# A change to a kernel

A Trainium2 kernel in raw Bass. Each change is traced through the code before it is run; then its result is given, and at the end why.

## The inputs

From the reference program:

~~~python
kernel_name = 'mk_conv_preact_d2_conv_nchw64_c0c82d'
~~~

The reference program's inputs, by name, type and shape:

~~~text
x: float32 [4, 64, 512, 512]
L0_conv_w: float32 [1, 1, 3]
L1_conv_dl1_w1: float32 [16, 16]
L1_conv_dl1_b1: float32 [16]
L1_conv_dl1_w2: float32 [144, 16]
L1_conv_dl1_b2: float32 [144]
L1_conv_dl2_w1: float32 [16, 16]
L1_conv_dl2_b1: float32 [16]
L1_conv_dl2_w2: float32 [400, 16]
L1_conv_dl2_b2: float32 [400]
L1_conv_fs_hid_w: float32 [144, 48]
L1_conv_fs_hid_b: float32 [144]
L1_conv_fs_dw_w: float32 [144, 3, 3]
L1_conv_fs_dw_b: float32 [144]
L1_conv_fs_ln_w: float32 [48]
L1_conv_fs_ln_b: float32 [48]
L1_conv_fs_out_w: float32 [48, 48]
L1_conv_fs_out_b: float32 [48]
L1_conv_last_w: float32 [64, 64]
L1_conv_last_b: float32 [64]
~~~

## The kernel

This version passes the check below. Parts that the changes do not touch are left out, as marked.

~~~python
from contextlib import ExitStack
import numpy as np
import concourse.bass as bass
from concourse import mybir
F32 = mybir.dt.float32
F16 = mybir.dt.float16
ALU = mybir.AluOpType
ACT = mybir.ActivationFunctionType
AX = mybir.AxisListType.X
C = 64
NL = 16
NF = C - NL
PS = 8
WIN = PS + 2
NWIN = WIN * WIN
PX = PS * PS
NSPEC = 128
NG = 2 * NSPEC + PX
HID_SCALE = 64.0
SPEC_SCALE = 8.0
LO = 64
SETK = 9 + 25 + 2
# ... lines 23 to 25 left out
QKB = 8
VB = 16
def spectral_rows():
    rows = []
# ... lines 30 to 41 left out
def dft_tables():
    rows = spectral_rows()
    y, x = np.meshgrid(np.arange(PS), np.arange(PS), indexing="ij")
    E = np.zeros((10, NG, NWIN + 1))
    inverse = np.zeros((NSPEC, PX))
# ... lines 47 to 91 left out
def bands(H):
    out = []
    n = -(-H // LB_ROWS)
    for i in range(n):
        r0, r1 = i * H // n, (i + 1) * H // n
# ... lines 97 to 100 left out
def program(nc, t):
    x, out, scratch = t["x"], t["out"], t["local_scratch"]
    B, _, H, W = x.shape
    HW = H * W
    HH = H // 2
    NPR = H // PS
    PW = W // PS
    NPAIR = PW // 2
    SR = 8
    NST = HH // SR
    NCH = NPAIR // 8
    NS1 = PW // 4
    NQK, NV = NF // QKB, NF // VB
    HWID = W // 2
    NRG = PS * HWID // 512
    RPG = PS // NRG
    BANDS = bands(H)
    NB = len(BANDS)
    assert W == 512 and NPAIR % 8 == 0 and NST % 2 == 0 and NS1 == 16 and NRG == 4
    ctx = ExitStack()
    with ctx:
        def sb(name, shape, dt=F32):
            return ctx.enter_context(nc.sbuf_tensor(name, shape, dt))
        def sem(name):
            return ctx.enter_context(nc.semaphore(name))
        banks = ctx.enter_context(nc.psum_tensor("banks", [128, 8, 512], F32))
        K = {n: sb(n, list(t[n].shape)) for n in ("center", "chan_avg", "identity", "inverse")}
# ... lines 128 to 134 left out
        ln_w = sb("ln_w", [2 * NF, 1])
# ... lines 136 to 140 left out
        final_w = sb("final_w", [128, 2, C])
        G = [sb(f"G_{part}", [NWIN + 1, NF, NG], F16) for part in ("hi", "lo")]
# ... lines 143 to 147 left out
        eps_ln = sb("eps_ln", [128, 1])
        s_const = sem("constants_loaded")
        s_set = sem("constants_set")
        sp_passed = sem("sync_passed_its_waits")
        early = ctx.enter_context(ExitStack())
        K["diagonals"] = early.enter_context(nc.sbuf_tensor("diagonals", [128, 138], F32))
        local_k = early.enter_context(nc.sbuf_tensor("local_k", [128, B * NL + 1, SETK], F32))
        with ExitStack() as st:
            for n in ("pair_avg", "quad_avg", "from_prev", "from_next", "pick_half0", "pick_half1",
                      "pick_freq", "pick_out", "side0", "side1", "ones_row", "w_scale", "bias_scale", "spread"):
                K[n] = st.enter_context(nc.sbuf_tensor(n, list(t[n].shape), F32))
            def sb1(name, shape):
                return st.enter_context(nc.sbuf_tensor(name, shape, F32))
            def sem1(name):
                return st.enter_context(nc.semaphore(name))
# ... lines 163 to 179 left out
            KB = sb1("KB", [NL, B, SETK])
# ... lines 181 to 201 left out
            with nc.Block() as block:
                @block.sync
                def _(sp):
# ... lines 205 to 234 left out
                    with sp.Fori(0, B) as b:
                        with sp.Fori(0, NST // 2) as n2:
                            for par in range(2):
                                sp.wait_ge(stat_done, b * NST + n2 * 2 + par + 1)
                                sp.sem_inc(sp_passed, 1)
# ... lines 240 to 242 left out
                def _(pool):
                    nc.gpsimd.memset(final_w[:, :, :], 0.0).then_inc(s_set, 1)
                    nc.gpsimd.memset(eps_gn[:, :], EPS_GN).then_inc(s_set, 1)
                    nc.gpsimd.memset(eps_ln[:, :], EPS_LN).then_inc(s_set, 1)
# ... lines 247 to 251 left out
                def _(pe):
                    pe.wait_ge(s_const, NCONST[0])
                    for n in range(NG // 32):
# ... lines 255 to 257 left out
                        kind = min(n * 32 // NSPEC, 2)
                        for j in range(32):
                            last = nc.tensor.matmul(banks[0:NWIN + 1, j // 8, (j % 8) * NF:(j % 8 + 1) * NF],
                                                    ebuf[:, j * (NWIN + 1):(j + 1) * (NWIN + 1)],
                                                    dw_wb[:, kind * NF:(kind + 1) * NF], start=True, stop=True)
                        last.then_inc(table_mm, 1)
                    last = nc.tensor.matmul(banks[0:2 * NF, 6, 0:C], out_w2[:, :, :].rearrange("m s c -> m (s c)"),
                                            last_wT[:, 0, :], start=True, stop=True)
                    last = nc.tensor.matmul(banks[:, 6, 100:101], last_wT[:, :, :].rearrange("m s c -> m (s c)"),
                                            out_b[:, :], start=True, stop=True)
                    last.then_inc(prep_pe, 1)
# ... lines 269 to 302 left out
                    for q in range(9):
                        last = nc.tensor.matmul(banks[0:NL, 6, 16 + q * B:16 + (q + 1) * B], w2T[0][:, q, :],
                                                hid[0][:, :], start=True, stop=True)
                    last.then_inc(prep_pe, 1)
# ... lines 307 to 310 left out
                    for q in range(25):
                        last = nc.tensor.matmul(banks[0:NL, 7, 16 + q * B:16 + (q + 1) * B], w2T[1][:, q, :],
                                                hid[1][:, :], start=True, stop=True)
                    last.then_inc(prep_pe, 1)
                    pe.wait_ge(prep_dve, 12)
                    for c in range(NL):
                        last = nc.tensor.matmul(banks[:, c // 3 % 6, c % 3 * B * SETK:(c % 3 + 1) * B * SETK],
                                                K["spread"][:, c * 128:(c + 1) * 128],
                                                KB[:, :, :].rearrange("p b q -> p (b q)"), start=True, stop=True)
                    last.then_inc(prep_pe, 1)
                @block.scalar
                def _(act):
# ... lines 323 to 332 left out
                    nc.scalar.activation(V["g"][:, :], V["t2"][:, :], ACT.Sigmoid).then_inc(prep_act, 1)
                    act.wait_ge(prep_dve, 8)
                    nc.scalar.activation(V["r2"][:, :], V["i2"][:, :], ACT.Sqrt).then_inc(prep_act, 1)
# ... lines 336 to 342 left out
                def _(dve):
                    v = nc.vector
                    dve.sem_inc(stat_done, 2)
                    steps = [0]
                    def link(ins):
                        steps[0] += 1
                        ins.then_inc(prep_chain, 1)
                        dve.wait_ge(prep_chain, steps[0])
# ... lines 351 to 366 left out
                    with dve.Fori(0, B) as b:
                        with dve.Fori(0, NST // 2) as n2:
                            for par in range(2):
                                n = n2 * 2 + par
                                dve.wait_ge(x_in[par], 16 * (b * (NST // 2) + n2) + 16)
# ... lines 372 to 376 left out
                    for b in range(B):
                        last = v.bn_aggr(mv[:, b, :], stats[:, b, :, :].rearrange("p n s -> p (n s)"))
# ... lines 379 to 399 left out
                    link(v.tensor_scalar(V["t1"][:, :], banks[:, 4, 32:32 + B], gate_w[:, 0:1], None, ALU.mult))
                    link(v.scalar_tensor_tensor(V["t1"][:, :], V["s"][:, :], gate_w[:, 1:2], V["t1"][:, :],
                                                ALU.mult, ALU.add))
                    link(v.scalar_tensor_tensor(V["t1"][:, :], banks[:, 4, 40:40 + B], gate_w[:, 2:3], V["t1"][:, :],
                                                ALU.mult, ALU.add))
                    done(v.tensor_scalar(V["t2"][:, :], V["t1"][:, :], 1.0 / HW, None, ALU.mult), 5)
# ... lines 406 to 446 left out
                    link(v.tensor_scalar(B49[:, :], AB[:, 1, :], K["ones_row"][:, :], None, ALU.add))
                    for b in range(B):
                        last = v.tensor_scalar(Bb[:, b, :], ones49[:, :], B49[:, b:b + 1], None, ALU.mult)
                    done(last, 10)
                    link(v.tensor_tensor(CS[:, :, :], H0[:, 3:5, :], H1[:, 3:5, :], ALU.add))
                    link(v.tensor_scalar(TOT[:, :], H0[:, 5, :], float(HW), None, ALU.mult))
                    for q in range(9):
# ... lines 454 to 457 left out
                        if dy:
                            link(v.tensor_tensor(dst, dst, side[:, 0, :], ALU.subtract))
                        if dx:
                            link(v.tensor_tensor(dst, dst, CS[:, 0 if dx > 0 else 1, :], ALU.subtract))
# ... lines 462 to 464 left out
                    v.tensor_scalar(in_a[:, :], AB[:, 0, :], K["ones_row"][:, :], None, ALU.add)
                    dve.wait_ge(prep_pe, 8)
                    for b in range(B):
                        link(v.tensor_scalar(bias_row[:, b, :], banks[0:NF + 1, b % 4, 0:3 * NF],
                                             K["bias_scale"][:, :], None, ALU.mult))
                        link(v.scalar_tensor_tensor(bias_row[:, b, :], hid_wb[:, :], K["w_scale"][:, :],
                                                    bias_row[:, b, :], ALU.mult, ALU.add))
                        v.tensor_copy(hid_m[0][LO:LO + NF + 1, b, :], bias_row[:, b, :])
                        link(v.tensor_copy(hid_m[0][0:NF + 1, b, :], bias_row[:, b, :]))
                        link(v.tensor_tensor(hid_m[1][0:NF + 1, b, :], bias_row[:, b, :], hid_m[0][0:NF + 1, b, :],
                                             ALU.subtract))
# ... lines 476 to 478 left out
                    link(v.tensor_tensor(PR[:, :, :], KB[:, :, 0:9], ST[:, :, :], ALU.mult))
                    link(v.tensor_reduce(pooled2[:, :], PR[:, :, :], AX, ALU.add))
                    done(v.tensor_scalar(pooled2s[:, :], pooled2[:, :], 1.0 / HW, None, ALU.mult), 11)
                    dve.wait_ge(prep_pe, 11)
                    for b in range(B):
                        v.tensor_tensor(KB[:, b, 9:34], banks[0:NL, 7, 16 + b:16 + 25 * B:B], b2[1][:, :], ALU.add)
                        v.tensor_copy(KB[:, b, 34:35], H0[:, 6, b:b + 1])
                        last = v.tensor_copy(KB[:, b, 35:36], H0[:, 7, b:b + 1])
                    done(last, 12)
# ... lines 488 to 491 left out
        with ExitStack() as st:
            def sb3(name, shape):
                return st.enter_context(nc.sbuf_tensor(name, shape, F32))
            def sem3(name):
                return st.enter_context(nc.semaphore(name))
# ... lines 497 to 515 left out
            with nc.Block() as block:
                def cells():
                    return [(n, n // NB, n % NB) for n in range(NSTEP)]
                def store_local(sp, k, n, b, c2):
                    ch, bd = n // NB, n % NB
                    r0, r1 = BANDS[bd][0]
                    sp.wait_ge(l_y2, k * NSTEP + n + 3)
                    sp.sem_inc(sp_passed, 1)
                    sp.dma_start(scratch[b, c2 * 2 + ch, r0:r1, :], y2[0:r1 - r0, n % 2, :]
                                 ).then_inc(l_st[n % 2], 16)
                @block.sync
                def _(sp):
                    sp.sem_inc(l_st[0], 1)
                    sp.sem_inc(l_st[1], 1)
                    with sp.Fori(0, B) as b:
                        with sp.Fori(0, NL // 2) as c2:
                            k = b * (NL // 2) + c2
                            for n, ch, bd in cells():
                                z0, z1 = BANDS[bd][2]
                                sp.wait_ge(l_z, k * NSTEP + n + 1)
                                sp.sem_inc(sp_passed, 1)
                                sp.dma_start(xl[0:z1 - z0, n % 2, :], x[b, c2 * 2 + ch, z0:z1, :]
                                             ).then_inc(l_in[n % 2], 16)
                                if n >= LAG:
                                    store_local(sp, k, n - LAG, b, c2)
                            for n in range(NSTEP - LAG, NSTEP):
                                store_local(sp, k, n, b, c2)
                    for n in (0, 1):
                        sp.wait_ge(l_st[n], 1 + 16 * (B * NL // 2) * NB)
                def y1_out(act, k, n):
# ... lines 546 to 548 left out
                    nc.scalar.copy(y1[0:a1 - a0, n % 2, 2:W + 2], banks[0:a1 - a0, n % 2, :]).then_inc(l_y1, 1)
                @block.scalar
                def _(act):
                    act.sem_inc(l_z, 2)
                    act.sem_inc(l_y1, 2)
                    act.wait_ge(l_set, 2)
                    with act.Fori(0, B) as b:
                        with act.Fori(0, NL // 2) as c2:
                            k = b * (NL // 2) + c2
                            for n, ch, bd in cells():
# ... lines 559 to 562 left out
                                nc.scalar.activation(zl[0:z1 - z0, n % 2, 1:W + 1], xl[0:z1 - z0, n % 2, :],
                                                     ACT.Identity, bias=taps[0:z1 - z0, ch, 35:36],
                                                     scale=taps[0:z1 - z0, ch, 34:35]).then_inc(l_z, 1)
# ... lines 566 to 568 left out
                @block.tensor
                def _(pe):
                    pe.sem_inc(l_p1, 2)
                    pe.sem_inc(l_p2, 2)
                    pe.wait_ge(l_set, 2)
                    def three(k, n):
                        ch, bd = n // NB, n % NB
                        (r0, r1), (a0, a1), (z0, z1) = BANDS[bd]
# ... lines 577 to 579 left out
                        for dx in range(3):
                            last = nc.tensor.matmul(banks[0:a1 - a0, n % 2, :],
                                                    T3[0:z1 - z0, ch, dx, off:off + a1 - a0],
                                                    zl[0:z1 - z0, n % 2, dx:dx + W], start=dx == 0, stop=dx == 2)
                        last.then_inc(l_p1, 1)
                    def five(k, n):
                        ch, bd = n // NB, n % NB
                        (r0, r1), (a0, a1), (z0, z1) = BANDS[bd]
                        pe.wait_ge(l_y1, k * NSTEP + n + 3)
                        pe.wait_ge(l_y2, k * NSTEP + n + 1)
                        off = r0 - a0
                        for dx in range(5):
                            last = nc.tensor.matmul(banks[0:r1 - r0, 2 + n % 2, :],
                                                    T5[0:a1 - a0, ch, dx, off:off + r1 - r0],
                                                    y1[0:a1 - a0, n % 2, dx:dx + W], start=dx == 0, stop=dx == 4)
                        last.then_inc(l_p2, 1)
                    with pe.Fori(0, B) as b:
                        with pe.Fori(0, NL // 2) as c2:
                            k = b * (NL // 2) + c2
# ... lines 599 to 605 left out
                @block.vector
                def _(dve):
                    v = nc.vector
                    for n in (0, 1):
                        v.memset(zl[:, n, :], 0.0)
                        last = v.memset(y1[:, n, :], 0.0)
                    last.then_inc(l_set, 2)
                    dve.sem_inc(l_y2, 2)
                    dve.sem_inc(l_chain, 1)
                    def matrices(cell, ch):
# ... lines 616 to 620 left out
                        for T, side, first in ((T3, 3, 0), (T5, 5, 9)):
                            for ky in range(side):
                                if ky:
                                    dve.wait_ge(l_chain, base + n)
                                for dx in range(side):
                                    s = 3 + ky - side // 2
                                    tap = taps[:, ch, first + ky * side + dx:first + ky * side + dx + 1]
                                    diagonal = K["diagonals"][:, s:s + 132]
                                    if ky == 0:
                                        i = v.tensor_scalar(T[:, ch, dx, :], diagonal, tap, None, ALU.mult)
                                    else:
                                        i = v.scalar_tensor_tensor(T[:, ch, dx, :], diagonal, tap, T[:, ch, dx, :],
                                                                   ALU.mult, ALU.add)
# ... lines 634 to 637 left out
                    def y2_out(k, n):
                        r0, r1 = BANDS[n % NB][0]
                        dve.wait_ge(l_p2, k * NSTEP + n + 3)
                        dve.wait_ge(l_st[n % 2], 16 * (k * NB + n // 2) + 1)
                        v.tensor_copy(y2[0:r1 - r0, n % 2, :], banks[0:r1 - r0, 2 + n % 2, :]).then_inc(l_y2, 1)
                    for _part in matrices(0, 0):
                        pass
                    with dve.Fori(0, B * NL // 2) as k:
                        for ch in range(2):
                            parts = matrices(2 * k + ch + 1, 1 - ch)
                            for n in range(ch * NB, (ch + 1) * NB):
                                next(parts, None)
                                if n == (ch + 1) * NB - 1:
                                    for _part in parts:
                                        pass
                                y2_out(k, n)
        early.close()
        band = sb("band", [NF + 1, WIN, W + 2])
        wins = sb("wins", [128, (W + 2) * WIN + 128 - NWIN], F16)
        hidden = [sb(f"hidden_{part}", [NWIN + 1, 3 * NF, PW], F16) for part in ("hi", "lo")]
# ... lines 658 to 666 stand in the diff
        ot = sb("ot", [128, PS, HWID])
        hid_cur = [sb(f"hid_cur_{part}", [128, 3 * NF], F16) for part in ("hi", "lo")]
        in_a_cur = sb("in_a_cur", [NF + 1, 1])
        a_cur = sb("a_cur", [128, 1])
# ... lines 671 to 676 stand in the diff
        wins_hi = sem("windows_high_parts")
        wins_lo = sem("windows_low_parts")
        s1_mm = sem("s1_products")
        s1_act = sem("hidden_high_parts")
        s1_dve = sem("hidden_low_parts")
        qk_mm = sem("qk_products")
        qk_act = sem("k_spectra_copied")
        qk_dve = sem("spectral_products")
        v_mm = sem("v_products")
        v_act = sem("v_copied")
        o_mm = sem("inverse_dft")
        o_act = sem("inverse_dft_copied")
        oc_mm = sem("centered")
        sq_act = sem("squared")
        var_mm = sem("variance")
        ln_act = sem("variance_log")
        r_act = sem("rstd_ready")
        vt_mm = sem("v_transposed")
        t_dve = sem("normed_ready")
        y_dve = sem("mixed_ready")
        fin_mm = sem("final_products")
        fin_dve = sem("final_sums")
        xr_in = sem("residual_x_in")
        y2_in = sem("local_branch_in")
# ... lines 701 to 718 stand in the diff
                nc.gpsimd.memset(band[:, :, :], 1.0).then_inc(m_set, 1)
# ... lines 720 to 727 stand in the diff
                pool.sem_inc(xa_done, 1)
                with pool.Fori(0, B) as b:
                    pool.wait_ge(cur_set, b + 1)
                    pool.sem_inc(pool_passed, 1)
                    with pool.Fori(0, NPR) as j:
                        k = b * NPR + j
                        after(pool, xr_in, 32 * (k + 1))
                        pool.sem_inc(pool_passed, 1)
                        nc.gpsimd.tensor_scalar(xa[:, :, :], xa[:, :, :], a_cur[:, :], c_cur[:, :],
                                                ALU.mult, ALU.add).then_inc(xa_done, 1)
            @block.sync
            def _(sp):
                for s in (xr_in, y2_in, stored):
                    sp.sem_inc(s, 1)
                sp.sem_inc(band_in, 1)
                sp.wait_ge(m_set, 8)
                def load_band(b, k, j, y0, n, at):
                    sp.dma_start(band[0:NF, at:at + n, 1:W + 1], x[b, NL:C, bass.ds(y0, n), :]
                                 ).then_inc(band_in, 16)
# ... lines 747 to 751 left out
                def load_rest(b, k, j):
                    after(sp, fin_dve, 4 * k)
                    sp.sem_inc(sp_passed, 1)
                    after(sp, fin_mm, 4 * k)
                    sp.sem_inc(sp_passed, 1)
                    for s in range(2):
                        sp.dma_start(xa[C * s:C * (s + 1), :, :],
                                     x[b, :, bass.ds(j * PS, PS), HWID * s:HWID * (s + 1)]).then_inc(xr_in, 16)
                        p = 2 * NF + NL * s
                        sp.dma_start(mixed[p:p + NL, :, :],
                                     scratch[b, :, bass.ds(j * PS, PS), HWID * s:HWID * (s + 1)]).then_inc(y2_in, 16)
                def store(b, k, j):
                    after(sp, fin_dve, 4 * (k + 1))
                    sp.sem_inc(sp_passed, 1)
                    for s in range(2):
                        sp.dma_start(out[b, :, bass.ds(j * PS, PS), HWID * s:HWID * (s + 1)],
                                     ot[C * s:C * (s + 1), :, :]).then_inc(stored, 16)
                def band_free(k):
                    after(sp, wins_lo, 4 * k)
                    sp.sem_inc(sp_passed, 1)
                with sp.Fori(0, B) as b:
                    k0 = b * NPR
                    band_free(k0)
                    set_row(0, "zeros")
                    set_row(WIN - 1, "ones")
                    sp.wait_ge(edge_rows_in, 64 * b + 32)
                    load_band(b, k0, 0, 0, PS + 1, 1)
                    band_free(k0 + 1)
                    set_row(0, "ones")
                    sp.wait_ge(edge_rows_in, 64 * b + 48)
                    load_band(b, k0 + 1, 1, PS - 1, WIN, 0)
# ... lines 783 to 799 stand in the diff
                sp.wait_ge(stored, 32 * B * NPR + 1)
            @block.tensor
            def _(pe):
                for s in (s1_mm, qk_mm, v_mm, o_mm, oc_mm, var_mm, vt_mm, fin_mm):
# ... lines 804 to 818 stand in the diff
                def split_product(to, ch, columns, o):
                    for n, (g, h) in enumerate(((0, 1), (0, 0), (1, 0))):
                        last = nc.tensor.matmul(to, G[g][:, ch, columns], hidden[h][:, o, :], start=n == 0, stop=n == 2)
                    return last
                def s2_qk(k, q):
                    if q == 0:
                        after(pe, s1_dve, 16 * k + 16)
                    elif q >= 2:
                        after(pe, qk_dve, 6 * k + q - 1)
                    for part in range(2):
                        for c in range(QKB):
                            ch = q * QKB + c
                            last = split_product(banks[:, q % 2 * 2 + part, c * PW:(c + 1) * PW], ch,
                                                 slice(part * NSPEC, (part + 1) * NSPEC), part * NF + ch)
                    last.then_inc(qk_mm, 1)
                def s2_v(k, r):
                    if r < 2:
                        after(pe, qk_dve, 6 * k + 5 + r)
                    else:
                        after(pe, v_act, 3 * k + 1)
                    for c in range(VB):
                        ch = r * VB + c
                        last = split_product(banks[0:PX, r % 2 * 2 + c // 8, c % 8 * PW:(c % 8 + 1) * PW], ch,
                                             slice(2 * NSPEC, NG), 2 * NF + ch)
# ... lines 843 to 876 stand in the diff
                        after(pe, y2_in, 32 * (k + 1))
# ... lines 878 to 908 stand in the diff
            def _(act):
                nc.scalar.preload_act_table_set("natural_log_exp_and_others")
                for s in (wins_hi, s1_act, qk_act, v_act, o_act, sq_act, ln_act, r_act):
                    act.sem_inc(s, 1)
                def window_hi(k, i):
                    if i == 0:
                        after(act, band_in, 16 * (k + 1))
# ... lines 916 to 958 stand in the diff
                    for i in range(4):
                        window_hi(b * NPR, i)
                    rows_of_batch(act, b, row)
            @block.vector
            def _(dve):
                v = nc.vector
                for s in (wins_lo, s1_dve, qk_dve, t_dve, y_dve, fin_dve):
                    dve.sem_inc(s, 1)
                def window_lo(k, i):
                    after(dve, wins_hi, 4 * k + i + 1)
                    lo, hi = window_part(i)
                    v.scalar_tensor_tensor(window_at(LO, lo, hi), band[:, :, lo:hi].rearrange("p y x -> p x y"),
                                           in_a_cur[:, :], window_at(0, lo, hi), ALU.mult, ALU.subtract
# ... lines 972 to 978 stand in the diff
                    v.scalar_tensor_tensor(mixed[0:2 * NF, :, 64 * c:64 * (c + 1)],
                                           normed[:, :].rearrange("p (y x) -> p y x", y=PS), ln_b[:, :],
                                           banks[0:2 * NF, BVT, :].rearrange("p (y x) -> p y x", y=PS),
                                           ALU.add, ALU.mult).then_inc(y_dve, 1)
                def final(k, f):
                    if f == 0:
                        after(dve, xa_done, k + 1)
# ... lines 986 to 1013 stand in the diff
                        v.tensor_copy(hid_cur[part][:, :], hid_m[part][:, bass.ds(b, 1), :].rearrange("p b o -> p (b o)"))
                    v.tensor_copy(in_a_cur[:, :], in_a[:, bass.ds(b, 1)])
                    v.tensor_copy(a_cur[:, :], res_a[:, bass.ds(b, 1)])
                    v.tensor_copy(c_cur[:, :], res_c[:, bass.ds(b, 1)]).then_inc(cur_set, 1)
                    for i in range(4):
                        window_lo(b * NPR, i)
                    rows_of_batch(dve, b, row)
def kernel(**inputs):
    import numpy as _np
    import concourse.bacc as _bacc
    from concourse import mybir as _mybir
    from concourse.bass_utils import run_bass_kernel_spmd as _run
    def a(name):
        return _np.asarray(inputs[name])
    def twice(v):
        return _np.concatenate([v, v]).reshape(-1, 1)
    table, inverse = dft_tables()
    arrays = dict(shape_constants())
    arrays["inverse"] = inverse
    arrays["dft"] = table.reshape(NG // 32, 10, 32 * (NWIN + 1))
    B, _, H, W = a("x").shape
# ... lines 1035 to 1038 left out
    for n, side in ((1, 3), (2, 5)):
        pre = f"L1_conv_dl{n}_"
        arrays[f"mlp{n}_w1T"] = a(pre + "w1").T
        arrays[f"mlp{n}_b1"] = a(pre + "b1").reshape(NL, 1)
        arrays[f"mlp{n}_w2T"] = a(pre + "w2").reshape(NL, side * side, NL).transpose(2, 1, 0)
# ... lines 1044 to 1046 left out
    arrays["ln_w"] = twice(a("L1_conv_fs_ln_w"))
# ... lines 1048 to 1055 left out
    t = {n: nc.dram_tensor(f"in_{n}_dram", v.shape, f32, kind="ExternalInput").ap() for n, v in arrays.items()}
    t["out"] = nc.dram_tensor("out_0_dram", (B, C, H, W), f32, kind="ExternalOutput").ap()
    t["local_scratch"] = nc.dram_tensor("local_scratch", (B, NL, H, W), f32, kind="Internal").ap()
# ... lines 1059 to 1061 left out
~~~

## The check

Each version is built for the chip and then run in the instruction-level simulator with its race detector on. The run must end, and the outputs must be finite and agree with the reference within bounds. A version can fail by a data race, a semaphore race, a deadlock, NaN or inf, wrong values, a read of memory that it has not written, or a refusal by the build. The simulator fills memory that was never written with NaN and refuses most reads of bytes that still belong to an earlier tile. The race detector takes semaphore waits and drains, with what follows from them, as order. Queue order serves between TensorE's matmuls and transposes, except in the row-tile case below; on another engine it does not order a compute instruction's write after an earlier compute instruction's read, whatever the distance. It also counts as data races, when nothing orders them, two engines on one PSUM bank and 32-partition quadrant, reads included; two matmuls from different row tiles of one tiling mode into one bank and quadrant; and two Pool instructions in which different Q7 cores both read or both write the same 16 partitions, the cores being counted from each operand's start partition. A wait on an engine's compute instruction covers its earlier compute instructions. Most reads of SBUF or PSUM bytes last written under another tensor's name are refused, padding included.

## Change 1, to the kernel above

~~~diff
--- before.py
+++ after.py
@@ -658,9 +658,9 @@
         prod = sb("prod", [NSPEC, NPAIR, 2, NF])
         vpix = sb("vpix", [PX, NPAIR, 2, NF])
         kspec = sb("kspec", [NSPEC, 2, QKB * PW])
-        osb = sb("osb", [128, 512])
-        sq = sb("sq", [128, 512])
-        rstd = sb("rstd", [2 * NF, 512])
+        osb = sb("osb", [128, NCH, 512])
+        sq = sb("sq", [128, 2, 512])
+        rstd = sb("rstd", [2 * NF, 2, 512])
         normed = sb("normed", [2 * NF, 512])
         mixed = sb("mixed", [128, PS, HWID])
         xa = sb("xa", [128, PS, HWID])
@@ -671,6 +671,7 @@
         c_cur = sb("c_cur", [128, 1])
         m_set = sem("main_tiles_set")
         band_in = sem("band_in")
+        pe_passed = sem("pe_passed_its_waits")
         pool_passed = sem("pool_passed_its_waits")
         edge_rows_in = sem("edge_rows_of_band_in")
         cur_set = sem("batch_coefficients_set")
@@ -701,18 +702,47 @@
         xa_done = sem("residual_scaled")
         stored = sem("output_stored")
         BO, BOC, BVAR, BVT = 4, 5, 6, 7
+        BCEN = (BOC, BO)
+        BFIN = (BVAR, BVT)
         def after(eng, s, count):
             eng.wait_ge(s, count + 1)
+        BLOCKS = [f"s{m}" for m in range(NS1)] + [f"q{q}" for q in range(NQK)] + [f"v{r}" for r in range(NV)]
+        PLAN = {"s1": ["o0"], "s2": ["f0"], "s4": ["o1"], "s5": ["f1"], "s7": ["o2"], "s8": ["f2"],
+                "s10": ["o3"], "s11": ["f3"], "s13": ["c0"], "s15": ["c1", "r0", "t0"],
+                "q1": ["r1"], "q2": ["c2", "t1"], "q3": ["r2", "c3"], "q4": ["r3", "t2"], "q5": ["t3"]}
+        PLAN_ACT = {"s1": ["o0"], "s4": ["o1"], "s7": ["o2"], "s10": ["o3"], "s13": ["c0"], "s15": ["c1", "r0"],
+                    "q1": ["r1", "w0"], "q2": ["c2", "w1"], "q3": ["r2", "c3"], "q4": ["r3"],
+                    "q5": ["w2"], "v0": ["w3"]}
+        PLAN_DVE = {"s2": ["f0"], "s5": ["f1"], "s8": ["f2"], "s11": ["f3"],
+                    "q0": ["n0"], "q1": ["n1"], "q2": ["w0"], "q3": ["w1", "n2"], "q4": ["n3"], "q5": ["w2"],
+                    "v0": ["w3"]}
         def rows_of_batch(eng, b, row):
             k0 = b * NPR
-            row(k0, None, True)
-            with eng.Fori(1, NPR - 1) as j:
-                row(k0 + j, k0 + j - 1, True)
-            row(k0 + (NPR - 1), k0 + (NPR - 2), False)
-            row(None, k0 + (NPR - 1), False)
+            row(k0, None, None, True)
+            row(k0 + 1, k0, None, True)
+            with eng.Fori(2, NPR - 1) as j:
+                row(k0 + j, k0 + j - 1, k0 + j - 2, True)
+            row(k0 + (NPR - 1), k0 + (NPR - 2), k0 + (NPR - 3), False)
+            row(None, k0 + (NPR - 1), k0 + (NPR - 2), False)
+            row(None, None, k0 + (NPR - 1), False)
+        def run_row(plan, main, steps, k, kl, kf, following):
+            for block in BLOCKS:
+                if k is not None:
+                    main[block[0]](k, int(block[1:]))
+                for step in plan.get(block, ()):
+                    kind, n = step[0], int(step[1:])
+                    if kind == "f":
+                        if kf is not None:
+                            steps[kind](kf, n)
+                    elif kind == "w":
+                        if following:
+                            steps[kind](k + 1, n)
+                    elif kl is not None:
+                        steps[kind](kl, n)
         def window_part(i):
             return i * (W // 4), (i + 1) * (W // 4) + (2 if i == 3 else 0)
-        PART_BEHIND = {4: 0, 8: 1, 12: 2, 15: 3}
+        def s1_slot(m):
+            return (m + 1) % 2 * 2
         with nc.Block() as block:
             @block.gpsimd
             def _(pool):
@@ -720,8 +750,8 @@
                 nc.gpsimd.memset(hidden[0][:, :, :], 1.0).then_inc(m_set, 1)
                 nc.gpsimd.memset(hidden[1][:, :, :], 0.0).then_inc(m_set, 1)
                 nc.gpsimd.memset(wins[:, :], 0.0).then_inc(m_set, 1)
-                nc.gpsimd.memset(osb[:, :], 0.0).then_inc(m_set, 1)
-                nc.gpsimd.memset(sq[:, :], 0.0).then_inc(m_set, 1)
+                nc.gpsimd.memset(osb[:, :, :], 0.0).then_inc(m_set, 1)
+                nc.gpsimd.memset(sq[:, :, :], 0.0).then_inc(m_set, 1)
                 pool.wait_ge(m_set, 6)
                 nc.gpsimd.memset(band[:, :, 0:1], 0.0).then_inc(m_set, 1)
                 nc.gpsimd.memset(band[:, :, W + 1:W + 2], 0.0).then_inc(m_set, 1)
@@ -783,17 +813,19 @@
                     band_free(k0 + 2)
                     load_band(b, k0 + 2, 2, 2 * PS - 1, WIN, 0)
                     load_rest(b, k0, 0)
-                    with sp.Fori(3, NPR - 1) as j:
+                    band_free(k0 + 3)
+                    load_band(b, k0 + 3, 3, 3 * PS - 1, WIN, 0)
+                    with sp.Fori(4, NPR - 1) as j:
                         band_free(k0 + j)
                         load_band(b, k0 + j, j, j * PS - 1, WIN, 0)
-                        store(b, k0 + j - 3, j - 3)
-                        load_rest(b, k0 + j - 2, j - 2)
+                        store(b, k0 + j - 4, j - 4)
+                        load_rest(b, k0 + j - 3, j - 3)
                     j = NPR - 1
                     band_free(k0 + j)
                     set_row(WIN - 1, "zeros")
                     sp.wait_ge(edge_rows_in, 64 * b + 64)
                     load_band(b, k0 + j, j, j * PS - 1, WIN - 1, 0)
-                    for j in range(NPR - 3, NPR):
+                    for j in range(NPR - 4, NPR):
                         store(b, k0 + j - 1, j - 1)
                         load_rest(b, k0 + j, j)
                     store(b, k0 + NPR - 1, NPR - 1)
@@ -804,15 +836,17 @@
                     pe.sem_inc(s, 1)
                 pe.wait_ge(m_set, 8)
                 def s1(k, m):
-                    if m == 0:
+                    if m == 1:
                         after(pe, v_act, 3 * k)
                     elif m >= 2:
                         after(pe, s1_dve, 16 * k + m - 1)
                     after(pe, wins_lo, 4 * k + min(m // 4 + 1 + (m % 4 == 3), 4))
+                    if m == 0:
+                        pe.wait_ge(v_act, 3 * k)
                     for i in range(4):
                         x0 = (4 * m + i) * PS
                         for part in range(2):
-                            last = nc.tensor.matmul(banks[:, m % 2 * 2 + i // 2, i % 2 * 3 * NF:(i % 2 + 1) * 3 * NF],
+                            last = nc.tensor.matmul(banks[:, s1_slot(m) + i // 2, i % 2 * 3 * NF:(i % 2 + 1) * 3 * NF],
                                                     wins[:, x0 * WIN:x0 * WIN + 128], hid_cur[part][:, :],
                                                     start=part == 0, stop=part == 1)
                     last.then_inc(s1_mm, 1)
@@ -843,34 +877,35 @@
                     last.then_inc(v_mm, 1)
                 def chunk_out(bank, i):
                     return banks[0:2 * NF, bank, :].rearrange("p (y i x) -> p y i x", y=PS, i=8)[:, :, i, :]
-                def norm_step(k, m):
-                    c, step = m // 4, m % 4
-                    if step == 0:
-                        if c == 0:
-                            after(pe, fin_dve, 4 * k)
-                        after(pe, o_act, 4 * k + c)
-                        for i in range(8):
-                            last = nc.tensor.matmul(chunk_out(BO, i),
-                                                    prod[:, 8 * c + i, :, :].rearrange("p s c -> p (s c)"),
-                                                    K["inverse"][:, :].rearrange("p (y x) -> p y x", y=PS),
-                                                    start=True, stop=True)
-                        last.then_inc(o_mm, 1)
-                    elif step == 1:
-                        after(pe, o_act, 4 * k + c + 1)
-                        after(pe, t_dve, 4 * k + c)
-                        nc.tensor.matmul(banks[:, BOC, :], K["center"][:, :], osb[:, :],
-                                         start=True, stop=True).then_inc(oc_mm, 1)
-                    elif step == 2:
-                        after(pe, sq_act, 4 * k + c + 1)
-                        after(pe, ln_act, 4 * k + c)
-                        after(pe, y_dve, 4 * k + c)
-                        nc.tensor.matmul(banks[:, BVAR, :], K["chan_avg"][:, :], sq[:, :],
-                                         start=True, stop=True).then_inc(var_mm, 1)
-                        for i in range(8):
-                            last = nc.tensor.transpose(chunk_out(BVT, i),
-                                                       vpix[:, 8 * c + i, :, :].rearrange("p s c -> p (s c)"),
-                                                       K["identity"][:, :].rearrange("p (y x) -> p y x", y=PS))
-                        last.then_inc(vt_mm, 1)
+                def inverse_dft(k, c):
+                    after(pe, t_dve, 4 * k)
+                    after(pe, o_act, 4 * k + c)
+                    for i in range(8):
+                        last = nc.tensor.matmul(chunk_out(BO, i),
+                                                prod[:, 8 * c + i, :, :].rearrange("p s c -> p (s c)"),
+                                                K["inverse"][:, :].rearrange("p (y x) -> p y x", y=PS),
+                                                start=True, stop=True)
+                    last.then_inc(o_mm, 1)
+                def center(k, c):
+                    after(pe, o_act, 4 * k + (c + 1 if c == 0 else NCH))
+                    after(pe, t_dve, 4 * k + max(c - 1, 0))
+                    nc.tensor.matmul(banks[:, BCEN[c % 2], :], K["center"][:, :], osb[:, c, :],
+                                     start=True, stop=True).then_inc(oc_mm, 1)
+                def variance(k, c):
+                    if c == 0:
+                        after(pe, fin_dve, 4 * k)
+                    after(pe, ln_act, 4 * k + c)
+                    after(pe, sq_act, 4 * k + c + 1)
+                    nc.tensor.matmul(banks[:, BVAR, :], K["chan_avg"][:, :], sq[:, c % 2, :],
+                                     start=True, stop=True).then_inc(var_mm, 1)
+                def transpose_v(k, c):
+                    after(pe, y_dve, 4 * k + c)
+                    pe.sem_inc(pe_passed, 1)
+                    for i in range(8):
+                        last = nc.tensor.transpose(chunk_out(BVT, i),
+                                                   vpix[:, 8 * c + i, :, :].rearrange("p s c -> p (s c)"),
+                                                   K["identity"][:, :].rearrange("p (y x) -> p y x", y=PS))
+                    last.then_inc(vt_mm, 1)
                 def final(k, f):
                     if f == 0:
                         after(pe, y_dve, 4 * k + 4)
@@ -878,31 +913,19 @@
                         after(pe, ln_act, 4 * k + 4)
                     elif f >= 2:
                         after(pe, fin_dve, 4 * k + f - 1)
-                    nc.tensor.matmul(banks[:, BO if f % 2 == 0 else BVAR, :],
-                                     final_w[:, :, :].rearrange("p s c -> p (s c)"),
+                    nc.tensor.matmul(banks[:, BFIN[f % 2], :], final_w[:, :, :].rearrange("p s c -> p (s c)"),
                                      mixed[:, f * RPG:(f + 1) * RPG, :].rearrange("p r x -> p (r x)"),
                                      start=True, stop=True).then_inc(fin_mm, 1)
-                def row(k, kl, following):
-                    for m in range(NS1):
-                        if k is not None:
-                            s1(k, m)
-                        if kl is not None:
-                            norm_step(kl, m)
-                    for q in range(NQK):
-                        if k is not None:
-                            s2_qk(k, q)
-                        if kl is not None and 1 <= q <= NRG:
-                            final(kl, q - 1)
-                    for r in range(NV):
-                        if k is not None:
-                            s2_v(k, r)
+                def row(*which):
+                    run_row(PLAN, {"s": s1, "q": s2_qk, "v": s2_v},
+                            {"o": inverse_dft, "c": center, "r": variance, "t": transpose_v, "f": final}, *which)
                 with pe.Fori(0, B) as b:
                     pe.wait_ge(cur_set, b + 1)
                     rows_of_batch(pe, b, row)
             def hidden_at(part, m):
                 return hidden[part][0:NWIN, :, 4 * m:4 * m + 4].rearrange("p o (b t) -> p b t o", b=2)
             def hidden_from(m):
-                return banks[0:NWIN, m % 2 * 2:m % 2 * 2 + 2, 0:6 * NF].rearrange("p b (t o) -> p b t o", t=2)
+                return banks[0:NWIN, s1_slot(m):s1_slot(m) + 2, 0:6 * NF].rearrange("p b (t o) -> p b t o", t=2)
             def window_at(p, lo, hi):
                 return wins[p:p + NF + 1, lo * WIN:hi * WIN].rearrange("p (x y) -> p x y", y=WIN)
             @block.scalar
@@ -916,43 +939,37 @@
                     lo, hi = window_part(i)
                     nc.scalar.activation(window_at(0, lo, hi), band[:, :, lo:hi].rearrange("p y x -> p x y"),
                                          ACT.Copy, scale=in_a_cur[:, :]).then_inc(wins_hi, 1)
-                def norm_step(k, m):
-                    c, step = m // 4, m % 4
-                    if step == 0:
-                        after(act, o_mm, 4 * k + c + 1)
-                        nc.scalar.copy(osb[0:2 * NF, :], banks[0:2 * NF, BO, :]).then_inc(o_act, 1)
-                    elif step == 1:
-                        after(act, oc_mm, 4 * k + c + 1)
-                        nc.scalar.activation(sq[0:2 * NF, :], banks[0:2 * NF, BOC, :], ACT.Square).then_inc(sq_act, 1)
-                    elif step == 2:
-                        after(act, var_mm, 4 * k + c + 1)
-                        after(act, t_dve, 4 * k + c)
-                        nc.scalar.activation(rstd[:, :], banks[0:2 * NF, BVAR, :], ACT.Ln, bias=eps_ln[0:2 * NF, :]
-                                             ).then_inc(ln_act, 1)
-                        after(act, ln_act, 4 * k + c + 1)
-                        nc.scalar.activation(rstd[:, :], rstd[:, :], ACT.Exp, scale=-0.5).then_inc(r_act, 1)
-                def row(k, kl, following):
-                    for m in range(NS1):
-                        if k is not None:
-                            after(act, s1_mm, 16 * k + m + 1)
-                            nc.scalar.activation(hidden_at(0, m), hidden_from(m), ACT.Copy, scale=1 / HID_SCALE
-                                                 ).then_inc(s1_act, 1)
-                        if following and m in PART_BEHIND:
-                            window_hi(k + 1, PART_BEHIND[m])
-                        if kl is not None:
-                            norm_step(kl, m)
-                    if k is None:
-                        return
-                    for q in range(NQK):
-                        after(act, qk_mm, 6 * k + q + 1)
-                        after(act, qk_dve, 6 * k + max(q - 1, 0))
-                        nc.scalar.copy(kspec[:, q % 2, :], banks[:, q % 2 * 2 + 1, :]).then_inc(qk_act, 1)
-                    for r in range(NV):
-                        after(act, v_mm, 3 * k + r + 1)
-                        nc.scalar.activation(vpix[:, :, :, r * VB:(r + 1) * VB].rearrange("p i s c -> p c s i"),
-                                             banks[0:PX, r % 2 * 2:r % 2 * 2 + 2, :]
-                                             .rearrange("p b (c s i) -> p (b c) s i", s=2, i=NPAIR),
-                                             ACT.Copy, scale=1 / SPEC_SCALE).then_inc(v_act, 1)
+                def hidden_hi(k, m):
+                    after(act, s1_mm, 16 * k + m + 1)
+                    nc.scalar.activation(hidden_at(0, m), hidden_from(m), ACT.Copy, scale=1 / HID_SCALE
+                                         ).then_inc(s1_act, 1)
+                def copy_k(k, q):
+                    after(act, qk_mm, 6 * k + q + 1)
+                    after(act, qk_dve, 6 * k + max(q - 1, 0))
+                    nc.scalar.copy(kspec[:, q % 2, :], banks[:, q % 2 * 2 + 1, :]).then_inc(qk_act, 1)
+                def copy_v(k, r):
+                    after(act, v_mm, 3 * k + r + 1)
+                    nc.scalar.activation(vpix[:, :, :, r * VB:(r + 1) * VB].rearrange("p i s c -> p c s i"),
+                                         banks[0:PX, r % 2 * 2:r % 2 * 2 + 2, :]
+                                         .rearrange("p b (c s i) -> p (b c) s i", s=2, i=NPAIR),
+                                         ACT.Copy, scale=1 / SPEC_SCALE).then_inc(v_act, 1)
+                def copy_o(k, c):
+                    after(act, o_mm, 4 * k + c + 1)
+                    nc.scalar.copy(osb[0:2 * NF, c, :], banks[0:2 * NF, BO, :]).then_inc(o_act, 1)
+                def square(k, c):
+                    after(act, oc_mm, 4 * k + c + 1)
+                    nc.scalar.activation(sq[0:2 * NF, c % 2, :], banks[0:2 * NF, BCEN[c % 2], :], ACT.Square
+                                         ).then_inc(sq_act, 1)
+                def inverse_deviation(k, c):
+                    after(act, var_mm, 4 * k + c + 1)
+                    after(act, t_dve, 4 * k + max(c - 1, 0))
+                    nc.scalar.activation(rstd[:, c % 2, :], banks[0:2 * NF, BVAR, :], ACT.Ln,
+                                         bias=eps_ln[0:2 * NF, :]).then_inc(ln_act, 1)
+                    after(act, ln_act, 4 * k + c + 1)
+                    nc.scalar.activation(rstd[:, c % 2, :], rstd[:, c % 2, :], ACT.Exp, scale=-0.5).then_inc(r_act, 1)
+                def row(*which):
+                    run_row(PLAN_ACT, {"s": hidden_hi, "q": copy_k, "v": copy_v},
+                            {"o": copy_o, "c": square, "r": inverse_deviation, "w": window_hi}, *which)
                 act.wait_ge(m_set, 8)
                 with act.Fori(0, B) as b:
                     act.wait_ge(cur_set, b + 1)
@@ -972,7 +989,7 @@
                                            ).then_inc(wins_lo, 1)
                 def norm(k, c):
                     after(dve, r_act, 4 * k + c + 1)
-                    v.scalar_tensor_tensor(normed[:, :], banks[0:2 * NF, BOC, :], ln_w[:, :], rstd[:, :],
+                    v.scalar_tensor_tensor(normed[:, :], banks[0:2 * NF, BCEN[c % 2], :], ln_w[:, :], rstd[:, c % 2, :],
                                            ALU.mult, ALU.mult).then_inc(t_dve, 1)
                     after(dve, t_dve, 4 * k + c + 1)
                     after(dve, vt_mm, 4 * k + c + 1)
@@ -986,28 +1003,22 @@
                         after(dve, stored, 32 * k)
                     after(dve, fin_mm, 4 * k + f + 1)
                     rows = slice(f * RPG, (f + 1) * RPG)
-                    v.tensor_tensor(ot[:, rows, :], banks[:, BO if f % 2 == 0 else BVAR, :]
+                    v.tensor_tensor(ot[:, rows, :], banks[:, BFIN[f % 2], :]
                                     .rearrange("p (r x) -> p r x", r=RPG), xa[:, rows, :], ALU.add).then_inc(fin_dve, 1)
-                def row(k, kl, following):
-                    for m in range(NS1):
-                        if k is not None:
-                            after(dve, s1_act, 16 * k + m + 1)
-                            v.scalar_tensor_tensor(hidden_at(1, m), hidden_from(m), 1 / HID_SCALE, hidden_at(0, m),
-                                                   ALU.mult, ALU.subtract).then_inc(s1_dve, 1)
-                        if following and m in PART_BEHIND:
-                            window_lo(k + 1, PART_BEHIND[m])
-                        if kl is not None and m % 4 == 3:
-                            norm(kl, m // 4)
-                    for q in range(NQK):
-                        if k is not None:
-                            after(dve, qk_mm, 6 * k + q + 1)
-                            after(dve, qk_act, 6 * k + q + 1)
-                            v.tensor_tensor(prod[:, :, :, q * QKB:(q + 1) * QKB].rearrange("p i s c -> p c s i"),
-                                            banks[:, q % 2 * 2, :].rearrange("p (c s i) -> p c s i", s=2, i=NPAIR),
-                                            kspec[:, q % 2, :].rearrange("p (c s i) -> p c s i", s=2, i=NPAIR),
-                                            ALU.mult).then_inc(qk_dve, 1)
-                        if kl is not None and 1 <= q <= NRG:
-                            final(kl, q - 1)
+                def hidden_lo(k, m):
+                    after(dve, s1_act, 16 * k + m + 1)
+                    v.scalar_tensor_tensor(hidden_at(1, m), hidden_from(m), 1 / HID_SCALE, hidden_at(0, m),
+                                           ALU.mult, ALU.subtract).then_inc(s1_dve, 1)
+                def spectral_product(k, q):
+                    after(dve, qk_mm, 6 * k + q + 1)
+                    after(dve, qk_act, 6 * k + q + 1)
+                    v.tensor_tensor(prod[:, :, :, q * QKB:(q + 1) * QKB].rearrange("p i s c -> p c s i"),
+                                    banks[:, q % 2 * 2, :].rearrange("p (c s i) -> p c s i", s=2, i=NPAIR),
+                                    kspec[:, q % 2, :].rearrange("p (c s i) -> p c s i", s=2, i=NPAIR),
+                                    ALU.mult).then_inc(qk_dve, 1)
+                def row(*which):
+                    run_row(PLAN_DVE, {"s": hidden_lo, "q": spectral_product, "v": lambda k, r: None},
+                            {"n": norm, "f": final, "w": window_lo}, *which)
                 dve.wait_ge(m_set, 8)
                 with dve.Fori(0, B) as b:
                     for part in range(2):
~~~

### Trace

1. The hunks in order.
 - Tiles: `osb` becomes [128,4,512], `sq` [128,2,512], `rstd` [96,2,512]. `normed` stays a single [96,512].
 - Semaphore `pe_passed` is new. `BCEN=(5,4)` and `BFIN=(6,7)` are new.
 - The plan tables, `rows_of_batch` with two lagging rows, `run_row` and `s1_slot` are new.
 - Pool memsets follow the new shapes.
 - Sync: `load_rest` and `store` move one row later, and band 3 is peeled.
 - PE: `s1` bank waits change. `norm_step` splits into `inverse_dft`, `center`, `variance` and `transpose_v`. `final` uses banks 6 and 7.
 - ACT: the same steps become functions, on `osb[c]`, `sq[c%2]` and `rstd[c%2]`.
 - DVE: `norm` reads `BCEN[c%2]` and `rstd[:, c%2, :]`. `final` reads `BFIN`. The order follows `PLAN_DVE`.

2. Space. Growth is 6144+2048+2048 = 10240 bytes per partition. The large visible main tiles are G 61440, prod+vpix 24576, kspec 4096, osb 8192, sq+rstd 8192, normed 2048, mixed+xa+ot 24576, band 20560, wins 10336 and hidden 36864. They total 200880 bytes, against about 208 KiB. Small constants and per-batch tables take part of the remaining bytes, about 12,000. Some allocations are in left-out lines, so the total cannot be formed; nothing printed exceeds the limit.

3. Does `s1` overwrite a live bank? m=0 now uses banks 2,3, last used by v1 of the previous row. `pe.wait_ge(v_act, 3 * k)` with the initial 1 means 3k-1 copies done. For k=1 that is raw 3, so v0 and v1 are copied. For k=0 it is raw 0, met at once, and no earlier row exists. m=1 uses banks 0,1 and waits for 3k copies, so v2 is done. m=2 waits for one `s1_dve`. m=15 sits in banks 0,1, and q0 waits for all 16. q2 waits for product 0, v0 for five products, v1 for six. These close.

4. Banks 4 and 5. `inverse_dft(k,0)` waits `t_dve` 4k, so the previous row's norm 3 has read bank 4; each later c waits for the previous copy. `center` 1 writes bank 4 after `o_act` 4k+4. `center` 2 (bank 5) waits for `t_dve` 4k+1, norm 0. `center` 3 (bank 4) waits for 4k+2, norm 1. Each norm waited for `r_act`, which is behind its square on ACT. Closed.

5. Banks 6 and 7. `final(kf,0)` writes bank 6 after `ln_act` 4kf+4, and `final(kf,1)` writes bank 7 after `y_dve` 4kf+4 from f=0. f2 and f3 wait for `fin_dve` 4kf+1 and +2. `variance(kl,0)` at s15 waits `fin_dve` 4kl = 4(kf+1), which releases bank 6, and bank 7 for `t0` queued behind it. Later variances wait for the previous Ln, later transposes for the previous `y_dve`. Closed.

6. SBUF across engines. `sq[0]` is rewritten by square 2, which waits for center 2 at q2, after r0 in PE order. Square 3 waits for c3 at q3, after r1 at q1. `rstd[c%2]` is rewritten by Ln c after `t_dve` 4k+c-1, so norm c-2 has read it. `osb[c]` waits for a later PE product. `prod` is rewritten after a `qk_mm` that follows o3. `vpix` is rewritten after a `v_mm` that follows t3. `wins` is rewritten at ACT q1, after a `qk_mm` that follows all `s1`. `osb` and `sq` are fully memset, so partitions 96:128 are zeros under their own names.

7. Is there a cycle in waits? PE c2 at q2 needs norm 0, whose inputs r0 and t0 are at s15. DVE n1 needs t1 at q2, and PE q2 needs only product 0. n2 needs t2 at q4, and q4 needs product 2, which DVE issues before n2. n3 needs t3 at q5, which needs product 3 and y2. Sync at j=4 stores row 0, whose finals run in row 2, then loads row 1's remainder for row 3. At the tail, j=NPR-4 stores NPR-5 and loads NPR-4, continuing the loop's last pair (NPR-6, NPR-5). No cycle.

8. `normed` has one slot. The DVE lines are `after(dve, r_act, 4 * k + c + 1)`, then a write of `normed[:, :]` with `t_dve`, then waits on `t_dve` and `vt_mm`, then the product that reads `normed` and increments `y_dve`. Norm c+1 overwrites what that product read. What makes y(c) complete before write c+1? Formerly PE executed `after(pe, y_dve, 4 * k + c)` before `variance` c, so `r_act` c+1 carried y(c-1) back to DVE.

9. Now that wait is in `transpose_v`. In row(k0+1, k0), write kl=k0=0. DVE does product q0, n0, product q1, n1. Between y0's read and n1's write it waits for `qk_mm` q1, `qk_act` q1 and `r_act` 2.
 - `qk_mm` q1: PE q1 has no DVE wait; the newest earlier ones are `s1_dve` 16k+16 at q0, and `fin_dve` 0, `y_dve` 0 at s15.
 - `qk_act` q1: ACT waits `qk_dve` 6k+max(0,0)=6k, from before this row's products.
 - `r_act` 2: ACT waits `var_mm` 2 and `t_dve` 4k+0. PE r1 waits `ln_act` 1 and `sq_act` 2. Square 1 waits for center 1, which waits `t_dve` 4k+0.
 None is a DVE instruction at or after y0.

10. Does a later wait cover it? PE first waits `y_dve` 1 in t1 at q2, behind r1 at q1. n1's own `vt_mm` wait comes after its write. The wait on `t_dve` inside n0 orders n0's write before y0's read, but does not cover the read. So n1's write to `normed` is unordered with y0's read, and on DVE queue order does not serve for a write after an earlier read. The Trainium skill's Vector page ("VectorE: DVE Perf Modes") likewise says that the DRAIN between DVE operations is a start-to-start gap and no data-visibility fence.

11. A middle case, n2 against y1. `r_act` 3 comes from PE r2 at q3, behind t1 (waits y0), c2 (waits norm 0) and q3 (waits product 1). All of those precede y1. c3's wait for norm 1 is behind r2 and also precedes y1. n2 is uncovered too. The omission does not depend on timing.

12. The sync, window, bank and space changes hold as far as printed. The fault met first is `normed`: the write by norm 1 after the read of norm 0's product, in the second row call. Values would likely come out right, but the race detector should report a data race on SBUF.

Verdict before the run: it fails with a data race (chance of passing: 8 in 100).

### Result

The version failed with a data race.

~~~text
RaceCondition: Single-core race (core 0)
WRITE(normed) without proper synchronization with prior op READ(normed) which is DVE instruction #4002, but this WRITE is only synchronized with DVE instructions through #4001.
Prior Instruction I-6658 : DVE TensorScalarPtr wait:S[v_transposed]>=R[DVE_tmp_6447] out=[dt.float32@mixed_set:[[2048, 96], [256, 8], [1, 64]]] in=[dt.float32@normed_set:[[512, 96], [1, 512]], dt.float32@ln_b_set:[[1, 96], [1, 1]], dt.float32@banks_set+3584:[[4096, 96], [1, 512]]] op0=AluOpType.add reverse0=False op1=AluOpType.mult reverse1=False apply_transpose=False is_tensor_scalar_addr=False is_scalar_tensor_tensor=True is_tensor_tensor_scan=False negate_second_output=False  update:S[mixed_ready]++1
Current Instruction I-6665 : DVE TensorScalarPtr wait:S[rstd_ready]>=R[DVE_tmp_6451] out=[dt.float32@normed_set:[[512, 96], [1, 512]]] in=[dt.float32@banks_set+2048:[[4096, 96], [1, 512]], dt.float32@ln_w_set:[[1, 96], [1, 1]], dt.float32@rstd_set+512:[[1024, 96], [1, 512]]] op0=AluOpType.mult reverse0=False op1=AluOpType.mult reverse1=False apply_transpose=False is_tensor_scalar_addr=False is_scalar_tensor_tensor=True is_tensor_tensor_scan=False negate_second_output=False  update:S[normed_ready]++1
~~~

## Trying a fix

Steps 8 to 11 found it. The message's READ(normed), DVE #4002 or I-6658, is the product incrementing `mixed_ready` (`y_dve`); the WRITE, I-6665, is a following `norm` with only DVE through #4001 ordered. Its `rstd_set+512` marks the odd slot, as in n1.

~~~diff
--- before.py
+++ after.py
@@ -989,4 +989,5 @@
                                            ).then_inc(wins_lo, 1)
                 def norm(k, c):
+                    after(dve, y_dve, 4 * k + c)
                     after(dve, r_act, 4 * k + c + 1)
                     v.scalar_tensor_tensor(normed[:, :], banks[0:2 * NF, BCEN[c % 2], :], ln_w[:, :], rstd[:, c % 2, :],
~~~

Before norm c of row k, exactly 4k+c products were issued, so with the initial 1 the wait asks for 4k+c+1 and covers the last reader of `normed`, in every row and in the tail calls. DVE waits only for its own earlier instructions, so no cycle arises, and no tile grows. The remaining risk is a second fault that the first report hid, in the new bank or row schedule or in a left-out line. Chance of passing: 89 in 100.

The patched version passed the check.

The run confirms that the wait on `y_dve` closes the race, and the check finds no second fault; the patched version was not run on a chip. It cures the fault: the count 4k+c names just the products issued before norm c, so nothing newer is awaited. It gives up only the chance for a norm's write to start before the last product completes. Only `norm` writes the single `normed` tile, so no other place needs it.

## Why change 1 failed

The deciding rule comes from the check: Vector queue order does not order a write after an earlier read, whatever the distance. Before the change, the `y_dve` wait stood ahead of the variance matmul, so the `r_act` count that `norm` awaits carried the previous product's completion.

Chip harm is not settled. The Trainium skill's Vector page measures stale reads after writes, where one intervening Vector operation removed them. Here the order is a write after a read. A spectral product stands between norm 1 and the product of chunk 0, except in the tail call `row(None, k0 + (NPR - 1), k0 + (NPR - 2), False)`, where `k` is `None`, `spectral_product` is skipped and norm 1 follows at once.

The trace in hindsight. The forecast before the first run was right, and its verdict named the kind of fault. Steps 8 to 10 decided it, and they hold. The message's addresses fit step 9: bank 4 and the second `rstd` slot belong to an odd chunk, and the product's output at no offset in `mixed` is chunk 0, so the write is norm 1. The even case of step 11, norm 2 after the product of chunk 1, recounts as uncovered but was not run to its own message; the added wait covers it as well. Step 2 left the space total open because allocations are left out; the build went through. Step 12's remark that values would likely come out right was not tested.

To carry over. When a software pipeline is reordered and a wait moves to another step, list each tile or slot whose reuse that wait ordered, directly or through other engines. Check that some chain of waits, or a drain, still puts the next write after the last read, even when both are on one engine's queue; in the check, between compute instructions queue order alone serves only on TensorE, except across row tiles.
